# A change to a kernel

A Trainium2 kernel in raw Bass. Each change is traced through the code before it is run; then its result is given, and at the end why.

## The inputs

From the reference program:

~~~python
kernel_name = 'mk_conv_seq_d1_conv_nchw256_r2_398f8d'
_drawn_inputs = setup_inputs
def setup_inputs(seed: int=0):
    np.random.seed(seed)
    _w = jnp.asarray
    def _rec_inputs():
        import jax
        import jax.numpy as jnp
        _gk = jax.random.key(seed)
        x = -0.0002928 + 1 * jax.random.normal(jax.random.fold_in(_gk, 1), (4, 128, 32, 32), jnp.float32)
        return x
    x = _rec_inputs()
    def _L0_conv_setup():
        import jax, jax.numpy as jnp
        import numpy as np
        EPS = 1e-05
        N_GROUPS = 4
        key = jax.random.key(seed)
        ks = jax.random.split(key, 4)
        B, C, H, W = (4, 128, 32, 32)
        x = jax.random.normal(ks[0], (B, C, H, W), dtype=jnp.float32)
        gn_gamma = jnp.ones((C,), dtype=jnp.float32)
        gn_beta = jnp.zeros((C,), dtype=jnp.float32)
        w_qkv = jax.random.normal(ks[1], (3 * C, C), dtype=jnp.float32) / np.sqrt(C)
        b_qkv = jnp.zeros((3 * C,), dtype=jnp.float32)
        w_out = jax.random.normal(ks[2], (C, C), dtype=jnp.float32) / np.sqrt(C)
        b_out = jnp.zeros((C,), dtype=jnp.float32)
        return {'x': x, 'gn_gamma': gn_gamma, 'gn_beta': gn_beta, 'w_qkv': w_qkv, 'b_qkv': b_qkv, 'w_out': w_out, 'b_out': b_out}
    _L0_conv_all = _L0_conv_setup()
    _L0_conv_in = {k: v for k, v in _L0_conv_all.items() if k in ('gn_gamma', 'gn_beta', 'w_qkv', 'b_qkv', 'w_out', 'b_out')}
    del _L0_conv_all
    return {'x': x, 'L0_conv_gn_gamma': _L0_conv_in['gn_gamma'], 'L0_conv_gn_beta': _L0_conv_in['gn_beta'], 'L0_conv_w_qkv': _L0_conv_in['w_qkv'], 'L0_conv_b_qkv': _L0_conv_in['b_qkv'], 'L0_conv_w_out': _L0_conv_in['w_out'], 'L0_conv_b_out': _L0_conv_in['b_out']}
def setup_inputs(seed=0):
    import zlib
    import numpy as np
    out = dict(_drawn_inputs(seed))
    spreads = {'L0_conv_gn_gamma': (1.0, 0.2),
     'L0_conv_gn_beta': (0.0, 0.1),
     'L0_conv_b_qkv': (0.0, 0.1),
     'L0_conv_b_out': (0.0, 0.1)}
    factors = {}
    for name, (base, spread) in spreads.items():
        noise = np.random.default_rng([zlib.crc32(name.encode()), seed]).standard_normal(out[name].shape)
        drawn = base * np.exp(spread * noise) if base else spread * noise
        out[name] = jnp.asarray(drawn.astype(out[name].dtype))
    for name, factor in factors.items():
        out[name] = (out[name] * factor).astype(out[name].dtype)
    return out
~~~

## The kernel

This version passes the check below.

~~~python
import concourse.bass as bass
from concourse import mybir
from contextlib import ExitStack
def attention_kernel(nc, x, gamma, beta, w_qkv, b_qkv, w_out, b_out, out):
    fp32 = mybir.dt.float32
    fp32r = mybir.dt.float32r
    ALU = mybir.AluOpType
    ACT = mybir.ActivationFunctionType
    AX = mybir.AxisListType
    BATCHES, C, H, W = x.shape
    N = H * W
    GROUPS = 4
    CG = C // GROUPS
    EPS = 1e-5
    SCALE = float(C) ** -0.5
    HALF = 512
    HALVES = N // HALF
    BLOCKS = N // 128
    QB = HALF // 128
    KB = HALF // 128
    PAIR = BLOCKS // QB
    PJ = 6
    K0, K1, Q0, Q1, VA, VB = range(PJ)
    RING = 4
    x_v = x.rearrange("b c h w -> b c (h w)")
    out_v = out.rearrange("b c h w -> b c (h w)")
    ctx = ExitStack()
    with ctx:
        def sb(name, shape, dt=fp32):
            return ctx.enter_context(nc.sbuf_tensor(name, shape, dt))
        def ps(name, shape):
            return ctx.enter_context(nc.psum_tensor(name, shape, fp32))
        def sem(name):
            return ctx.enter_context(nc.semaphore(name))
        xs = sb("xs", [C, BATCHES * N])
        wqkv = sb("wqkv", [128, 3, C])
        wout = sb("wout", [128, C])
        vec_rows = sb("vec_rows", [6, C])
        vecs = sb("vecs", [C, 6])
        GAMMA, BETA, BQ, BK, BV, BOUT = (vecs[:, i:i + 1] for i in range(6))
        ident = sb("ident", [128, 128])
        group_mean = sb("group_mean", [128, 128])
        minus_half = sb("minus_half", [128, BATCHES])
        wq_hi, wq_lo = sb("wq_hi", [C, C], fp32r), sb("wq_lo", [C, C], fp32r)
        wk_hi, wk_lo = sb("wk_hi", [C, C], fp32r), sb("wk_lo", [C, C], fp32r)
        wout_t = sb("wout_t", [C, C])
        wv_out = sb("wv_out", [C, C])
        bq_scaled = sb("bq_scaled", [C, 1])
        out_bias = sb("out_bias", [C, 1])
        stats = sb("stats", [C, BATCHES * HALVES, 6])
        mean_var = sb("mean_var", [C, BATCHES, 2])
        dev = sb("dev", [C, BATCHES])
        spread = sb("spread", [C, BATCHES])
        var_eps = sb("var_eps", [C, BATCHES])
        rstd = sb("rstd", [C, BATCHES])
        norm_a = sb("norm_a", [C, BATCHES])
        shift = sb("shift", [C, BATCHES])
        norm_b = sb("norm_b", [C, BATCHES])
        y = sb("y", [C, N])
        y_hi, y_lo = sb("y_hi", [C, N], fp32r), sb("y_lo", [C, N], fp32r)
        y_keys = sb("y_keys", [C, N])
        q_hi, q_lo = sb("q_hi", [C, N], fp32r), sb("q_lo", [C, N], fp32r)
        k_hi, k_lo = sb("k_hi", [C, 2 * N], fp32r), sb("k_lo", [C, 2 * N], fp32r)
        v_hi, v_lo = sb("v_hi", [128, N], fp32r), sb("v_lo", [128, N], fp32r)
        neg_max = sb("neg_max", [128, BLOCKS])
        row_sum = sb("row_sum", [128, BLOCKS])
        inv_sum = sb("inv_sum", [128, BLOCKS])
        probs = sb("probs", [128, RING, N])
        pt_hi = sb("pt_hi", [128, 2, BLOCKS, HALF], fp32r)
        pt_lo = sb("pt_lo", [128, 2, BLOCKS, HALF], fp32r)
        result = sb("result", [C, 2, HALF])
        scores = ps("scores", [128, 2, N])
        turned = ps("turned", [128, 2, HALF])
        mixed = ps("mixed", [C, HALF])
        projected = ps("projected", [128, HALF])
        FIRST_BANK = (projected, mixed, turned[:, 0, :], turned[:, 1, :])
        s_x = [sem(f"x_loaded{b}") for b in range(BATCHES)]
        s_x_half = sem("second_half_of_first_x_loaded")
        s_w = sem("weights_loaded")
        s_vecs = sem("vectors_loaded")
        s_vecs_turned = sem("vectors_turned")
        s_vecs_ready = sem("vectors_ready")
        s_const = sem("constants_made")
        s_step = sem("dve_step")
        s_means = sem("channel_means_ready")
        s_gmean = sem("group_means_ready")
        s_spread = sem("channel_spreads_ready")
        s_gvar = sem("group_variances_ready")
        s_var_eps = sem("variance_eps_ready")
        s_rstd = sem("rstd_ready")
        s_norm = sem("norm_ready")
        s_wt = sem("weights_turned")
        s_wt_hi = sem("weight_heads_ready")
        s_wt_done = sem("weights_evacuated")
        s_y = sem("y_ready")
        s_y_first = sem("half_of_first_y_ready")
        s_y_hi_first = sem("half_of_first_y_head_ready")
        s_y_lo_first = sem("half_of_first_y_tail_ready")
        s_y_hi = sem("y_head_ready")
        s_y_lo = sem("y_tail_ready")
        s_y_keys = sem("y_keys_ready")
        s_pj = sem("projected_ready")
        s_pj_hi = sem("projection_head_ready")
        s_pj_lo = sem("projection_tail_ready")
        s_scores = sem("scores_ready")
        s_max = sem("max_ready")
        s_exp = sem("exp_ready")
        s_inv = sem("inv_sum_ready")
        s_probs = sem("probs_normalised")
        s_turned = sem("probs_turned")
        s_pt_hi = sem("turned_head_ready")
        s_pt_lo = sem("turned_tail_ready")
        s_mixed = sem("mixed_chunk_done")
        s_result = sem("result_ready")
        s_stored = [sem("stored_even"), sem("stored_odd")]
        s_pool = sem("pool_go")
        block_ctx = ctx.enter_context(nc.Block())
        def wait(eng, s, value):
            if isinstance(value, int) and value <= 0:
                return
            eng.wait_ge(s, value)
        @block_ctx.sync
        def _(sp):
            sp.dma_start(xs[:, 0:HALF], x_v[0, :, 0:HALF]).then_inc(s_x[0], 16)
            sp.dma_start(wqkv[:, :, :], w_qkv.rearrange("(t p) c -> p t c", p=128)).then_inc(s_w, 16)
            sp.dma_start(wout[:, :], w_out).then_inc(s_w, 16)
            for b in range(1, BATCHES):
                sp.dma_start(xs[:, b * N:(b + 1) * N], x_v[b]).then_inc(s_x[b], 16)
            def store(b, g):
                sp.wait_ge(s_result, PAIR_GROUPS * b + g + 1)
                sp.dma_start(out_v[b, :, g * HALF:(g + 1) * HALF] if isinstance(b, int) else
                             out_v[bass.ds(b, 1), :, g * HALF:(g + 1) * HALF].rearrange("b c n -> (b c) n"),
                             result[:, g, :]).then_inc(s_stored[g], 16)
            with sp.Fori(0, BATCHES) as b:
                for g in range(PAIR_GROUPS):
                    store(b, g)
            for g in range(PAIR_GROUPS):
                sp.wait_ge(s_stored[g], 16 * BATCHES)
        @block_ctx.gpsimd
        def _(pool):
            pool.memset(ident[:, :], 0.0).then_inc(s_const, 1)
            pool.memset(group_mean[:, :], 0.0).then_inc(s_const, 1)
            pool.memset(minus_half[:, :], -0.5).then_inc(s_const, 1)
            pool.wait_ge(s_const, 3)
            pool.affine_select(out=ident[:, :], in_=ident[:, :], compare_op=ALU.not_equal, fill=1.0,
                               base=0, pattern=[[-1, 128]], channel_multiplier=1).then_inc(s_const, 1)
            for g in range(GROUPS):
                pool.wait_ge(s_const, 4 + g)
                pool.memset(group_mean[g * CG:(g + 1) * CG, g * CG:(g + 1) * CG], 1.0 / CG).then_inc(s_const, 1)
            def rstd_of(lo, hi, n):
                pool.wait_ge(s_var_eps, n)
                pool.tensor_tensor(rstd[:, lo:hi], var_eps[:, lo:hi], minus_half[:, lo:hi],
                                   ALU.pow).then_inc(s_rstd, 1)
            def y_tail(c):
                pool.wait_ge(s_y_hi, c)
                pool.tensor_tensor(y_lo[:, :], y[:, :], y_hi[:, :].bitcast(fp32),
                                   ALU.subtract).then_inc(s_y_lo, 1)
            def normalise(b, i):
                pool.wait_ge(s_inv, BLOCKS * b + i + 1)
                pool.sem_inc(s_pool, 1)
                pool.tensor_scalar(probs[:, i % RING, :], probs[:, i % RING, :], inv_sum[:, i:i + 1], 1.0,
                                   ALU.mult, ALU.mult).then_inc(s_probs, 1)
            rstd_of(0, 1, 1)
            normalise(0, 0)
            normalise(0, 1)
            def steps(b, lo, hi, last=False, first=False):
                for i in range(lo, hi):
                    if i == 3:
                        y_tail(b + 1)
                    if i + 2 < BLOCKS:
                        normalise(b, i + 2)
                    elif not last:
                        normalise(b + 1, i + 2 - BLOCKS)
                    if first and i == 0:
                        rstd_of(1, BATCHES, 2)
            steps(0, 0, QB, first=True)
            with pool.Fori(0, BATCHES - 1) as b:
                steps(b, QB, BLOCKS)
                steps(b + 1, 0, QB)
            steps(BATCHES - 1, QB, BLOCKS, last=True)
        @block_ctx.scalar
        def _(act):
            act.dma_start(xs[:, HALF:N], x_v[0, :, HALF:N]).then_inc(s_x_half, 16)
            row = 0
            for v in (gamma, beta, b_qkv, b_out):
                rows = v.shape[0] // C
                act.dma_start(vec_rows[row:row + rows, :],
                              v.rearrange("(t c) -> t c", c=C)).then_inc(s_vecs, 16)
                row += rows
            def y_head(c):
                act.wait_ge(s_y, c)
                act.wait_ge(s_pj, PJ * c - PJ + Q1 + 1)
                act.activation(y_hi[:, :], y[:, :], ACT.Copy).then_inc(s_y_hi, 1)
            def keep_y(c):
                wait(act, s_y, c)
                if not isinstance(c, int) or c >= 1:
                    act.wait_ge(s_pj, PJ * c)
                act.activation(y_keys[:, :], y[:, :], ACT.Copy).then_inc(s_y_keys, 1)
            def projection_head(c, p, bank=projected):
                act.wait_ge(s_pj, PJ * c + p + 1)
                bank = bank[:, 0:HALF]
                if p in (K0, K1):
                    half = bass.ds(c % 2 * N + (p - K0) * HALF, HALF)
                    act.activation(k_hi[:, half], bank, ACT.Identity, bias=BK).then_inc(s_pj_hi, 1)
                elif p in (Q0, Q1):
                    half = bass.ds((p - Q0) * HALF, HALF)
                    act.activation(q_hi[:, half], bank, ACT.Identity,
                                   bias=bq_scaled[:, :]).then_inc(s_pj_hi, 1)
                else:
                    half = bass.ds((p - VA) * HALF, HALF)
                    act.activation(v_hi[:, half], bank, ACT.Copy).then_inc(s_pj_hi, 1)
            def exponentials(b, i):
                act.wait_ge(s_max, BLOCKS * b + i + 1)
                wait(act, s_turned, 2 * (BLOCKS * b + i - RING + 1))
                act.activation(probs[:, i % RING, :], scores[:, i % 2, :], ACT.Exp,
                               bias=neg_max[:, i:i + 1], accum_out=row_sum[:, i:i + 1]).then_inc(s_exp, 1)
            def turned_heads(b, i):
                g = i // QB
                if i % QB == 0:
                    wait(act, s_mixed, QB * (PAIR_GROUPS * b + g - 1))
                for j in range(2):
                    act.wait_ge(s_turned, 2 * (BLOCKS * b + i) + j + 1)
                    act.activation(pt_hi[:, g, j * KB:(j + 1) * KB, i % QB * 128:(i % QB + 1) * 128],
                                   turned[:, j, :].rearrange("p (k n) -> p k n", k=KB),
                                   ACT.Copy).then_inc(s_pt_hi, 1)
            act.wait_ge(s_wt, 1)
            act.activation(wq_hi[:, :], turned[:, 0, 0:C], ACT.Copy, scale=SCALE).then_inc(s_wt_hi, 1)
            act.wait_ge(s_wt, 2)
            act.activation(wk_hi[:, :], turned[:, 1, 0:C], ACT.Copy).then_inc(s_wt_hi, 1)
            for h in range(HALVES):
                half = slice(h * HALF, (h + 1) * HALF)
                act.wait_ge(s_y_first, h + 1)
                act.activation(y_hi[:, half], y[:, half], ACT.Copy).then_inc(s_y_hi_first, 1)
            act.wait_ge(s_wt_done, 3)
            for p in (K0, K1, Q0, Q1):
                projection_head(0, p, FIRST_BANK[p])
            exponentials(0, 0)
            keep_y(0)
            exponentials(0, 1)
            def steps(b, lo, hi, last=False, first=False):
                for i in range(lo, hi):
                    if i == 4:
                        projection_head(b, VB)
                    if i == 5 and not last:
                        projection_head(b + 1, K1)
                    turned_heads(b, i)
                    if i == 2:
                        projection_head(b, VA)
                    if i in (4, 5, 7) and not last:
                        projection_head(b + 1, {4: K0, 5: Q0, 7: Q1}[i])
                    if i + 2 < BLOCKS:
                        exponentials(b, i + 2)
                    elif not last:
                        exponentials(b + 1, i + 2 - BLOCKS)
                    if i == 2:
                        y_head(b + 1)
                    if i == 6 and not last:
                        keep_y(b + 1)
            steps(0, 0, QB)
            with act.Fori(0, BATCHES - 1) as b:
                steps(b, QB, BLOCKS)
                steps(b + 1, 0, QB)
            steps(BATCHES - 1, QB, BLOCKS, last=True)
        @block_ctx.vector
        def _(dve):
            steps_done = [0]
            def step(ins):
                steps_done[0] += 1
                ins.then_inc(s_step, 1)
            def own_steps():
                dve.wait_ge(s_step, steps_done[0])
            def half_stats(b, h):
                if b > 0:
                    dve.wait_ge(s_x[b], 16)
                else:
                    dve.wait_ge((s_x[0], s_x_half)[h], 16)
                step(dve.bn_stats(stats[:, b * HALVES + h, :],
                                  xs[:, b * N + h * HALF:b * N + (h + 1) * HALF]))
            def channel_stats(lo, hi):
                own_steps()
                for b in range(lo, hi):
                    mm = dve.bn_aggr(mean_var[:, b, :], stats[:, b * HALVES:(b + 1) * HALVES, :]
                                     .rearrange("p a k -> p (a k)"))
                    mm.then_inc(s_means, 1)
            def channel_spreads(lo, hi, n, sums):
                dve.wait_ge(s_gmean, n)
                step(dve.tensor_tensor(dev[:, lo:hi], mean_var[:, lo:hi, 0], sums[:, lo:hi], ALU.subtract))
                own_steps()
                step(dve.tensor_tensor(spread[:, lo:hi], dev[:, lo:hi], dev[:, lo:hi], ALU.mult))
                own_steps()
                dve.tensor_tensor(spread[:, lo:hi], spread[:, lo:hi], mean_var[:, lo:hi, 1],
                                  ALU.add).then_inc(s_spread, 1)
            def variances(lo, hi, n, sums):
                dve.wait_ge(s_gvar, n)
                dve.tensor_scalar(var_eps[:, lo:hi], sums[:, 8 + lo:8 + hi], EPS, None,
                                  ALU.add).then_inc(s_var_eps, 1)
            def coefficients(lo, hi, n, sums):
                dve.wait_ge(s_rstd, n)
                step(dve.tensor_scalar(norm_a[:, lo:hi], rstd[:, lo:hi], GAMMA, None, ALU.mult))
                own_steps()
                step(dve.tensor_tensor(shift[:, lo:hi], norm_a[:, lo:hi], sums[:, lo:hi], ALU.mult))
                own_steps()
                dve.tensor_scalar(norm_b[:, lo:hi], shift[:, lo:hi], -1.0, BETA,
                                  ALU.mult, ALU.add).then_inc(s_norm, 1)
                dve.wait_ge(s_norm, n)
            def normalised(c, source):
                if isinstance(c, int) and c == 1:
                    dve.wait_ge(s_y_lo_first, HALVES)
                else:
                    dve.wait_ge(s_y_lo, c - 1)
                dve.wait_ge(s_y_keys, c)
                dve.tensor_scalar(y[:, :], xs[:, bass.ds(source * N, N)], norm_a[:, bass.ds(source, 1)],
                                  norm_b[:, bass.ds(source, 1)], ALU.mult, ALU.add).then_inc(s_y, 1)
            def projection_tail(c, p, bank=projected):
                dve.wait_ge(s_pj_hi, PJ * c + p + 1)
                bank = bank[:, 0:HALF]
                if p in (K0, K1):
                    half = bass.ds(c % 2 * N + (p - K0) * HALF, HALF)
                    dve.scalar_tensor_tensor(out=k_lo[:, half], in0=bank, scalar=BK,
                                             in1=k_hi[:, half].bitcast(fp32), op0=ALU.add,
                                             op1=ALU.subtract).then_inc(s_pj_lo, 1)
                elif p in (Q0, Q1):
                    half = bass.ds((p - Q0) * HALF, HALF)
                    dve.scalar_tensor_tensor(out=q_lo[:, half], in0=bank, scalar=bq_scaled[:, :],
                                             in1=q_hi[:, half].bitcast(fp32), op0=ALU.add,
                                             op1=ALU.subtract).then_inc(s_pj_lo, 1)
                else:
                    half = bass.ds((p - VA) * HALF, HALF)
                    dve.tensor_tensor(v_lo[:, half], bank, v_hi[:, half].bitcast(fp32),
                                      ALU.subtract).then_inc(s_pj_lo, 1)
            def maximum(b, i):
                dve.wait_ge(s_scores, BLOCKS * b + i + 1)
                dve.tensor_reduce(neg_max[:, i:i + 1], scores[:, i % 2, :], AX.X, ALU.max,
                                  negate=True).then_inc(s_max, 1)
            def inverse_sum(b, i):
                dve.wait_ge(s_exp, BLOCKS * b + i + 1)
                dve.reciprocal(inv_sum[:, i:i + 1], row_sum[:, i:i + 1]).then_inc(s_inv, 1)
            def turned_tails(b, i):
                g = i // QB
                for j in range(2):
                    dve.wait_ge(s_pt_hi, 2 * (BLOCKS * b + i) + j + 1)
                    at = (slice(None), g, slice(j * KB, (j + 1) * KB), slice(i % QB * 128, (i % QB + 1) * 128))
                    dve.tensor_tensor(pt_lo[at], turned[:, j, :].rearrange("p (k n) -> p k n", k=KB),
                                      pt_hi[at].bitcast(fp32), ALU.subtract).then_inc(s_pt_lo, 1)
            def results(b, g):
                group = PAIR_GROUPS * b + g
                dve.wait_ge(s_mixed, QB * (group + 1))
                if not isinstance(b, int) or b >= 1:
                    dve.wait_ge(s_stored[g], 16 * b)
                dve.scalar_tensor_tensor(out=result[:, g, :], in0=mixed[:, :], scalar=out_bias[:, :],
                                         in1=xs[:, bass.ds(b * N + g * HALF, HALF)], op0=ALU.add,
                                         op1=ALU.add).then_inc(s_result, 1)
            half_stats(0, 0)
            half_stats(0, 1)
            channel_stats(0, 1)
            dve.wait_ge(s_vecs_turned, 1)
            dve.tensor_copy(vecs[:, :], scores[:, 0, 0:6]).then_inc(s_vecs_ready, 1)
            channel_spreads(0, 1, 1, projected)
            dve.wait_ge(s_wt_hi, 1)
            dve.scalar_tensor_tensor(out=wq_lo[:, :], in0=turned[:, 0, 0:C], scalar=SCALE,
                                     in1=wq_hi[:, :].bitcast(fp32), op0=ALU.mult,
                                     op1=ALU.subtract).then_inc(s_wt_done, 1)
            variances(0, 1, 1, projected)
            dve.wait_ge(s_wt_hi, 2)
            dve.tensor_tensor(wk_lo[:, :], turned[:, 1, 0:C], wk_hi[:, :].bitcast(fp32),
                              ALU.subtract).then_inc(s_wt_done, 1)
            dve.wait_ge(s_vecs_ready, 1)
            dve.tensor_scalar(bq_scaled[:, :], BQ, SCALE, None, ALU.mult).then_inc(s_wt_done, 1)
            dve.wait_ge(s_wt, 3)
            dve.tensor_copy(wout_t[:, :], mixed[:, 0:C]).then_inc(s_wt_done, 1)
            coefficients(0, 1, 1, projected)
            for h in range(HALVES):
                half = slice(h * HALF, (h + 1) * HALF)
                dve.tensor_scalar(y[:, half], xs[:, half], norm_a[:, 0:1], norm_b[:, 0:1],
                                  ALU.mult, ALU.add).then_inc(s_y_first, 1)
            for h in range(HALVES):
                half = slice(h * HALF, (h + 1) * HALF)
                dve.wait_ge(s_y_hi_first, h + 1)
                dve.tensor_tensor(y_lo[:, half], y[:, half], y_hi[:, half].bitcast(fp32),
                                  ALU.subtract).then_inc(s_y_lo_first, 1)
            half_stats(1, 0)
            projection_tail(0, K0, FIRST_BANK[K0])
            projection_tail(0, K1, FIRST_BANK[K1])
            projection_tail(0, Q0, FIRST_BANK[Q0])
            projection_tail(0, Q1, FIRST_BANK[Q1])
            half_stats(1, 1)
            half_stats(2, 0)
            maximum(0, 0)
            dve.wait_ge(s_wt, 4)
            dve.tensor_copy(wv_out[:, :], scores[:, 1, 0:C]).then_inc(s_wt_done, 1)
            dve.tensor_tensor(out_bias[:, :], scores[:, 1, C:C + 1], BOUT, ALU.add).then_inc(s_wt_done, 1)
            inverse_sum(0, 0)
            half_stats(2, 1)
            maximum(0, 1)
            half_stats(3, 0)
            inverse_sum(0, 1)
            half_stats(3, 1)
            channel_stats(1, BATCHES)
            def steps(b, lo, hi, last=False, first=False):
                for i in range(lo, hi):
                    ahead = (b, i + 2) if i + 2 < BLOCKS else (b + 1, i + 2 - BLOCKS)
                    if i == 4:
                        projection_tail(b, VB)
                    if i == 5 and not last:
                        projection_tail(b + 1, K1)
                    if i + 2 < BLOCKS or not last:
                        maximum(*ahead)
                    turned_tails(b, i)
                    if i == 2:
                        projection_tail(b, VA)
                    if i in (4, 5, 7) and not last:
                        projection_tail(b + 1, {4: K0, 5: Q0, 7: Q1}[i])
                    if i + 2 < BLOCKS or not last:
                        inverse_sum(*ahead)
                    if first and i == 0:
                        channel_spreads(1, BATCHES, 2, mixed)
                        variances(1, BATCHES, 2, mixed)
                    if first and i == 1:
                        coefficients(1, BATCHES, 2, mixed)
                    if i == 2:
                        normalised(b + 1, (b + 1) % BATCHES)
                    if i == 3 and not first:
                        results(b - 1, 1)
                    if i == 7:
                        results(b, 0)
            steps(0, 0, QB, first=True)
            with dve.Fori(0, BATCHES - 1) as b:
                steps(b, QB, BLOCKS)
                steps(b + 1, 0, QB)
            steps(BATCHES - 1, QB, BLOCKS, last=True)
            results(BATCHES - 1, 1)
        @block_ctx.tensor
        def _(pe):
            def group_means(lo, hi, sums):
                pe.wait_ge(s_means, hi)
                pe.matmul(sums[:, lo:hi], group_mean[:, :], mean_var[:, lo:hi, 0],
                          start=True, stop=True).then_inc(s_gmean, 1)
            def group_variances(lo, hi, n, sums):
                pe.wait_ge(s_spread, n)
                pe.matmul(sums[:, 8 + lo:8 + hi], group_mean[:, :], spread[:, lo:hi],
                          start=True, stop=True).then_inc(s_gvar, 1)
            def split_product(to, w_hi, w_lo, m_hi, m_lo):
                pe.matmul(to, w_hi, m_hi, start=True, stop=False)
                pe.matmul(to, w_hi, m_lo, start=False, stop=False)
                return pe.matmul(to, w_lo, m_hi, start=False, stop=True)
            def projection(c, p, bank=projected):
                if bank is projected:
                    wait(pe, s_pj_lo, PJ * c + p)
                if p == K0 and not isinstance(c, int):
                    pe.wait_ge(s_y_lo, c)
                if p in (K0, K1, Q0, Q1):
                    h = (p - K0) % 2
                    w_hi, w_lo = (wk_hi, wk_lo) if p in (K0, K1) else (wq_hi, wq_lo)
                    half = slice(h * HALF, (h + 1) * HALF)
                    mm = split_product(bank[:, 0:HALF], w_hi[:, :], w_lo[:, :], y_hi[:, half], y_lo[:, half])
                else:
                    if p == VA:
                        pe.wait_ge(s_y_keys, c + 1)
                    for j in range(KB):
                        key = ((p - VA) * KB + j) * 128
                        mm = pe.matmul(projected[:, j * 128:(j + 1) * 128], y_keys[:, key:key + 128],
                                       wv_out[:, :], start=True, stop=True)
                mm.then_inc(s_pj, 1)
            def block_scores(b, i):
                if i == 0:
                    pe.wait_ge(s_pj_lo, PJ * b + Q0 + 1)
                if i == QB:
                    pe.wait_ge(s_pj_lo, PJ * b + Q1 + 1)
                wait(pe, s_exp, BLOCKS * b + i - 1)
                query = slice(i * 128, (i + 1) * 128)
                keys = [bass.ds(b % 2 * N + h * HALF, HALF) for h in range(HALVES)]
                to = [scores[:, i % 2, h * HALF:(h + 1) * HALF] for h in range(HALVES)]
                for h in range(HALVES):
                    pe.matmul(to[h], q_hi[:, query], k_hi[:, keys[h]], start=True, stop=False)
                    pe.matmul(to[h], q_hi[:, query], k_lo[:, keys[h]], start=False, stop=False)
                for h in range(HALVES):
                    mm = pe.matmul(to[h], q_lo[:, query], k_hi[:, keys[h]], start=False, stop=True)
                mm.then_inc(s_scores, 1)
            def turn(b, i):
                pe.wait_ge(s_probs, BLOCKS * b + i + 1)
                for j in range(2):
                    wait(pe, s_pt_lo, 2 * (BLOCKS * b + i - 1) + j + 1)
                    for k in range(KB):
                        key = (j * KB + k) * 128
                        mm = pe.transpose(turned[:, j, k * 128:(k + 1) * 128],
                                          probs[:, i % RING, key:key + 128], ident[:, :])
                    mm.then_inc(s_turned, 1)
            def mix(b, g, chunk):
                group = PAIR_GROUPS * b + g
                if chunk == 0:
                    wait(pe, s_result, group)
                if chunk % 2 == 0:
                    pe.wait_ge(s_pt_lo, 2 * (QB * group + QB - 1) + chunk // 2 + 1)
                    if g == 0:
                        pe.wait_ge(s_pj_lo, PJ * b + (VA, VB)[chunk // 2] + 1)
                for k in range(PAIR * chunk, PAIR * (chunk + 1)):
                    channels = slice(k * 128, (k + 1) * 128)
                    pe.matmul(mixed[:, :], v_hi[:, channels], pt_hi[:, g, k, :], start=(k == 0), stop=False)
                    pe.matmul(mixed[:, :], v_hi[:, channels], pt_lo[:, g, k, :], start=False, stop=False)
                    mm = pe.matmul(mixed[:, :], v_lo[:, channels], pt_hi[:, g, k, :], start=False,
                                   stop=(k == BLOCKS - 1))
                mm.then_inc(s_mixed, 1)
            pe.wait_ge(s_const, 4 + GROUPS)
            pe.wait_ge(s_vecs, 64)
            pe.transpose(scores[:, 0, 0:6], vec_rows[:, :], ident[0:6, 0:6]).then_inc(s_vecs_turned, 1)
            group_means(0, 1, projected)
            pe.wait_ge(s_w, 32)
            pe.transpose(turned[:, 0, 0:C], wqkv[:, 0, :], ident[:, :]).then_inc(s_wt, 1)
            pe.transpose(turned[:, 1, 0:C], wqkv[:, 1, :], ident[:, :]).then_inc(s_wt, 1)
            pe.transpose(mixed[:, 0:C], wout[:, :], ident[:, :]).then_inc(s_wt, 1)
            group_variances(0, 1, 1, projected)
            pe.wait_ge(s_norm, 1)
            pe.wait_ge(s_wt_done, 4)
            pe.wait_ge(s_y_lo_first, 1)
            projection(0, K0, FIRST_BANK[K0])
            pe.wait_ge(s_y_lo_first, 2)
            for p in (K1, Q0, Q1):
                projection(0, p, FIRST_BANK[p])
            pe.matmul(scores[:, 1, 0:C], wqkv[:, 2, :], wout_t[:, :], start=True, stop=True)
            pe.matmul(scores[:, 1, C:C + 1], wout_t[:, :], BV, start=True, stop=True).then_inc(s_wt, 1)
            block_scores(0, 0)
            pe.wait_ge(s_wt_done, 6)
            block_scores(0, 1)
            def steps(b, lo, hi, last=False, first=False):
                for i in range(lo, hi):
                    if first and i == 0:
                        group_means(1, BATCHES, mixed)
                    if i + 2 < BLOCKS:
                        block_scores(b, i + 2)
                    elif not last:
                        block_scores(b + 1, i + 2 - BLOCKS)
                    turn(b, i)
                    if first and i == 0:
                        group_variances(1, BATCHES, 2, mixed)
                    if i == 2:
                        projection(b, VA)
                    if i in (4, 5, 7) and not last:
                        projection(b + 1, {4: K0, 5: Q0, 7: Q1}[i])
                    if i >= QB:
                        mix(b, 0, i - QB)
                    elif not first:
                        mix(b - 1, 1, i)
                    if i == 3:
                        projection(b, VB)
                    if i == 4 and not last:
                        projection(b + 1, K1)
            steps(0, 0, QB, first=True)
            with pe.Fori(0, BATCHES - 1) as b:
                steps(b, QB, BLOCKS)
                steps(b + 1, 0, QB)
            steps(BATCHES - 1, QB, BLOCKS, last=True)
            for chunk in range(QB):
                mix(BATCHES - 1, 1, chunk)
PAIR_GROUPS = 2
_INS = ['x', 'L0_conv_gn_gamma', 'L0_conv_gn_beta', 'L0_conv_w_qkv', 'L0_conv_b_qkv', 'L0_conv_w_out',
        'L0_conv_b_out']
def kernel(**inputs):
    import numpy as _np
    import concourse.bacc as _bacc
    from concourse import mybir as _mybir
    from concourse.bass_utils import run_bass_kernel_spmd as _run
    nc = _bacc.Bacc("TRN2", target_bir_lowering=False, num_devices=1)
    arrays, args = {}, []
    for name in _INS:
        a = _np.ascontiguousarray(inputs[name])
        arrays[f"in_{name}_dram"] = a
        args.append(nc.dram_tensor(f"in_{name}_dram", a.shape, _mybir.dt.from_np(a.dtype), kind="ExternalInput").ap())
    shape = inputs['x'].shape
    args.append(nc.dram_tensor("out_0_dram", shape, _mybir.dt.float32, kind="ExternalOutput").ap())
    attention_kernel(nc, *args)
    r = _run(nc, [arrays], core_ids=[0])
    return r.results[0]["out_0_dram"]
~~~

## The check

Each version is built for the chip and then run in the instruction-level simulator with its race detector on. The run must end, and the outputs must be finite and agree with the reference within bounds. A version can fail by a data race, a semaphore race, a deadlock, NaN or inf, wrong values, a read of memory that it has not written, or a refusal by the build. The simulator fills memory that was never written with NaN and refuses most reads of bytes that still belong to an earlier tile.

## Change 1, to the kernel above

~~~diff
--- before.py
+++ after.py
@@ -1,7 +1,7 @@
 import concourse.bass as bass
 from concourse import mybir
 from contextlib import ExitStack
-def attention_kernel(nc, x, gamma, beta, w_qkv, b_qkv, w_out, b_out, out):
+def attention_kernel(nc, x, vectors, weights, out):
     fp32 = mybir.dt.float32
     fp32r = mybir.dt.float32r
     ALU = mybir.AluOpType
@@ -33,17 +33,15 @@
         def sem(name):
             return ctx.enter_context(nc.semaphore(name))
         xs = sb("xs", [C, BATCHES * N])
-        wqkv = sb("wqkv", [128, 3, C])
-        wout = sb("wout", [128, C])
-        vec_rows = sb("vec_rows", [6, C])
         vecs = sb("vecs", [C, 6])
         GAMMA, BETA, BQ, BK, BV, BOUT = (vecs[:, i:i + 1] for i in range(6))
+        ws = sb("ws", [128, 4, C])
+        WQ_T, WK_T, WV, WOUT_T = (ws[:, i, :] for i in range(4))
         ident = sb("ident", [128, 128])
         group_mean = sb("group_mean", [128, 128])
         minus_half = sb("minus_half", [128, BATCHES])
         wq_hi, wq_lo = sb("wq_hi", [C, C], fp32r), sb("wq_lo", [C, C], fp32r)
         wk_hi, wk_lo = sb("wk_hi", [C, C], fp32r), sb("wk_lo", [C, C], fp32r)
-        wout_t = sb("wout_t", [C, C])
         wv_out = sb("wv_out", [C, C])
         bq_scaled = sb("bq_scaled", [C, 1])
         out_bias = sb("out_bias", [C, 1])
@@ -78,8 +76,6 @@
         s_x_half = sem("second_half_of_first_x_loaded")
         s_w = sem("weights_loaded")
         s_vecs = sem("vectors_loaded")
-        s_vecs_turned = sem("vectors_turned")
-        s_vecs_ready = sem("vectors_ready")
         s_const = sem("constants_made")
         s_step = sem("dve_step")
         s_means = sem("channel_means_ready")
@@ -89,9 +85,10 @@
         s_var_eps = sem("variance_eps_ready")
         s_rstd = sem("rstd_ready")
         s_norm = sem("norm_ready")
-        s_wt = sem("weights_turned")
-        s_wt_hi = sem("weight_heads_ready")
-        s_wt_done = sem("weights_evacuated")
+        s_w_hi = sem("weight_heads_ready")
+        s_w_lo = sem("weight_tails_ready")
+        s_wv = sem("folded_weights_ready")
+        s_wv_out = sem("folded_weights_taken")
         s_y = sem("y_ready")
         s_y_first = sem("half_of_first_y_ready")
         s_y_hi_first = sem("half_of_first_y_head_ready")
@@ -122,8 +119,7 @@
         @block_ctx.sync
         def _(sp):
             sp.dma_start(xs[:, 0:HALF], x_v[0, :, 0:HALF]).then_inc(s_x[0], 16)
-            sp.dma_start(wqkv[:, :, :], w_qkv.rearrange("(t p) c -> p t c", p=128)).then_inc(s_w, 16)
-            sp.dma_start(wout[:, :], w_out).then_inc(s_w, 16)
+            sp.dma_start(ws[:, :, :], weights.rearrange("p (t c) -> p t c", t=4)).then_inc(s_w, 16)
             for b in range(1, BATCHES):
                 sp.dma_start(xs[:, b * N:(b + 1) * N], x_v[b]).then_inc(s_x[b], 16)
             def store(b, g):
@@ -171,7 +167,7 @@
                         normalise(b, i + 2)
                     elif not last:
                         normalise(b + 1, i + 2 - BLOCKS)
-                    if first and i == 0:
+                    if first and i == 1:
                         rstd_of(1, BATCHES, 2)
             steps(0, 0, QB, first=True)
             with pool.Fori(0, BATCHES - 1) as b:
@@ -181,18 +177,16 @@
         @block_ctx.scalar
         def _(act):
             act.dma_start(xs[:, HALF:N], x_v[0, :, HALF:N]).then_inc(s_x_half, 16)
-            row = 0
-            for v in (gamma, beta, b_qkv, b_out):
-                rows = v.shape[0] // C
-                act.dma_start(vec_rows[row:row + rows, :],
-                              v.rearrange("(t c) -> t c", c=C)).then_inc(s_vecs, 16)
-                row += rows
+            act.dma_start(vecs[:, :], vectors).then_inc(s_vecs, 16)
             def y_head(c):
                 act.wait_ge(s_y, c)
                 act.wait_ge(s_pj, PJ * c - PJ + Q1 + 1)
                 act.activation(y_hi[:, :], y[:, :], ACT.Copy).then_inc(s_y_hi, 1)
             def keep_y(c):
-                wait(act, s_y, c)
+                if isinstance(c, int):
+                    act.wait_ge(s_y_first, HALVES)
+                else:
+                    act.wait_ge(s_y, c)
                 if not isinstance(c, int) or c >= 1:
                     act.wait_ge(s_pj, PJ * c)
                 act.activation(y_keys[:, :], y[:, :], ACT.Copy).then_inc(s_y_keys, 1)
@@ -223,31 +217,31 @@
                     act.activation(pt_hi[:, g, j * KB:(j + 1) * KB, i % QB * 128:(i % QB + 1) * 128],
                                    turned[:, j, :].rearrange("p (k n) -> p k n", k=KB),
                                    ACT.Copy).then_inc(s_pt_hi, 1)
-            act.wait_ge(s_wt, 1)
-            act.activation(wq_hi[:, :], turned[:, 0, 0:C], ACT.Copy, scale=SCALE).then_inc(s_wt_hi, 1)
-            act.wait_ge(s_wt, 2)
-            act.activation(wk_hi[:, :], turned[:, 1, 0:C], ACT.Copy).then_inc(s_wt_hi, 1)
+            act.wait_ge(s_w, 16)
+            act.activation(wq_hi[:, :], WQ_T, ACT.Copy, scale=SCALE).then_inc(s_w_hi, 1)
+            act.activation(wk_hi[:, :], WK_T, ACT.Copy).then_inc(s_w_hi, 1)
+            act.wait_ge(s_norm, 1)
             for h in range(HALVES):
                 half = slice(h * HALF, (h + 1) * HALF)
-                act.wait_ge(s_y_first, h + 1)
-                act.activation(y_hi[:, half], y[:, half], ACT.Copy).then_inc(s_y_hi_first, 1)
-            act.wait_ge(s_wt_done, 3)
+                act.activation(y_hi[:, half], xs[:, half], ACT.Identity, scale=norm_a[:, 0:1],
+                               bias=norm_b[:, 0:1]).then_inc(s_y_hi_first, 1)
+            act.wait_ge(s_w_lo, 3)
             for p in (K0, K1, Q0, Q1):
                 projection_head(0, p, FIRST_BANK[p])
             exponentials(0, 0)
+            exponentials(0, 1)
             keep_y(0)
-            exponentials(0, 1)
             def steps(b, lo, hi, last=False, first=False):
                 for i in range(lo, hi):
                     if i == 4:
                         projection_head(b, VB)
-                    if i == 5 and not last:
-                        projection_head(b + 1, K1)
+                    if i in (5, 6) and not last:
+                        projection_head(b + 1, {5: K1, 6: Q0}[i])
                     turned_heads(b, i)
                     if i == 2:
                         projection_head(b, VA)
-                    if i in (4, 5, 7) and not last:
-                        projection_head(b + 1, {4: K0, 5: Q0, 7: Q1}[i])
+                    if i in (4, 7) and not last:
+                        projection_head(b + 1, {4: K0, 7: Q1}[i])
                     if i + 2 < BLOCKS:
                         exponentials(b, i + 2)
                     elif not last:
@@ -342,32 +336,28 @@
                     at = (slice(None), g, slice(j * KB, (j + 1) * KB), slice(i % QB * 128, (i % QB + 1) * 128))
                     dve.tensor_tensor(pt_lo[at], turned[:, j, :].rearrange("p (k n) -> p k n", k=KB),
                                       pt_hi[at].bitcast(fp32), ALU.subtract).then_inc(s_pt_lo, 1)
-            def results(b, g):
+            def results(b, g, bank=mixed):
                 group = PAIR_GROUPS * b + g
                 dve.wait_ge(s_mixed, QB * (group + 1))
                 if not isinstance(b, int) or b >= 1:
                     dve.wait_ge(s_stored[g], 16 * b)
-                dve.scalar_tensor_tensor(out=result[:, g, :], in0=mixed[:, :], scalar=out_bias[:, :],
+                dve.scalar_tensor_tensor(out=result[:, g, :], in0=bank[:, :], scalar=out_bias[:, :],
                                          in1=xs[:, bass.ds(b * N + g * HALF, HALF)], op0=ALU.add,
                                          op1=ALU.add).then_inc(s_result, 1)
             half_stats(0, 0)
             half_stats(0, 1)
             channel_stats(0, 1)
-            dve.wait_ge(s_vecs_turned, 1)
-            dve.tensor_copy(vecs[:, :], scores[:, 0, 0:6]).then_inc(s_vecs_ready, 1)
             channel_spreads(0, 1, 1, projected)
-            dve.wait_ge(s_wt_hi, 1)
-            dve.scalar_tensor_tensor(out=wq_lo[:, :], in0=turned[:, 0, 0:C], scalar=SCALE,
+            dve.wait_ge(s_w_hi, 1)
+            dve.scalar_tensor_tensor(out=wq_lo[:, :], in0=WQ_T, scalar=SCALE,
                                      in1=wq_hi[:, :].bitcast(fp32), op0=ALU.mult,
-                                     op1=ALU.subtract).then_inc(s_wt_done, 1)
+                                     op1=ALU.subtract).then_inc(s_w_lo, 1)
             variances(0, 1, 1, projected)
-            dve.wait_ge(s_wt_hi, 2)
-            dve.tensor_tensor(wk_lo[:, :], turned[:, 1, 0:C], wk_hi[:, :].bitcast(fp32),
-                              ALU.subtract).then_inc(s_wt_done, 1)
-            dve.wait_ge(s_vecs_ready, 1)
-            dve.tensor_scalar(bq_scaled[:, :], BQ, SCALE, None, ALU.mult).then_inc(s_wt_done, 1)
-            dve.wait_ge(s_wt, 3)
-            dve.tensor_copy(wout_t[:, :], mixed[:, 0:C]).then_inc(s_wt_done, 1)
+            dve.wait_ge(s_w_hi, 2)
+            dve.tensor_tensor(wk_lo[:, :], WK_T, wk_hi[:, :].bitcast(fp32),
+                              ALU.subtract).then_inc(s_w_lo, 1)
+            dve.wait_ge(s_vecs, 16)
+            dve.tensor_scalar(bq_scaled[:, :], BQ, SCALE, None, ALU.mult).then_inc(s_w_lo, 1)
             coefficients(0, 1, 1, projected)
             for h in range(HALVES):
                 half = slice(h * HALF, (h + 1) * HALF)
@@ -375,20 +365,21 @@
                                   ALU.mult, ALU.add).then_inc(s_y_first, 1)
             for h in range(HALVES):
                 half = slice(h * HALF, (h + 1) * HALF)
+                dve.wait_ge(s_y_first, h + 1)
                 dve.wait_ge(s_y_hi_first, h + 1)
                 dve.tensor_tensor(y_lo[:, half], y[:, half], y_hi[:, half].bitcast(fp32),
                                   ALU.subtract).then_inc(s_y_lo_first, 1)
-            half_stats(1, 0)
+            dve.wait_ge(s_wv, 1)
+            dve.tensor_copy(wv_out[:, :], scores[:, 1, 0:C]).then_inc(s_wv_out, 1)
+            dve.tensor_tensor(out_bias[:, :], scores[:, 1, C:C + 1], BOUT, ALU.add).then_inc(s_wv_out, 1)
             projection_tail(0, K0, FIRST_BANK[K0])
             projection_tail(0, K1, FIRST_BANK[K1])
             projection_tail(0, Q0, FIRST_BANK[Q0])
             projection_tail(0, Q1, FIRST_BANK[Q1])
+            half_stats(1, 0)
             half_stats(1, 1)
+            maximum(0, 0)
             half_stats(2, 0)
-            maximum(0, 0)
-            dve.wait_ge(s_wt, 4)
-            dve.tensor_copy(wv_out[:, :], scores[:, 1, 0:C]).then_inc(s_wt_done, 1)
-            dve.tensor_tensor(out_bias[:, :], scores[:, 1, C:C + 1], BOUT, ALU.add).then_inc(s_wt_done, 1)
             inverse_sum(0, 0)
             half_stats(2, 1)
             maximum(0, 1)
@@ -401,21 +392,26 @@
                     ahead = (b, i + 2) if i + 2 < BLOCKS else (b + 1, i + 2 - BLOCKS)
                     if i == 4:
                         projection_tail(b, VB)
+                    if i == 6 and not last:
+                        projection_tail(b + 1, Q0)
+                        turned_tails(b, i)
+                    if i + 2 < BLOCKS or not last:
+                        maximum(*ahead)
                     if i == 5 and not last:
                         projection_tail(b + 1, K1)
-                    if i + 2 < BLOCKS or not last:
-                        maximum(*ahead)
-                    turned_tails(b, i)
+                    if i != 6 or last:
+                        turned_tails(b, i)
                     if i == 2:
                         projection_tail(b, VA)
-                    if i in (4, 5, 7) and not last:
-                        projection_tail(b + 1, {4: K0, 5: Q0, 7: Q1}[i])
+                    if i in (4, 7) and not last:
+                        projection_tail(b + 1, {4: K0, 7: Q1}[i])
                     if i + 2 < BLOCKS or not last:
                         inverse_sum(*ahead)
                     if first and i == 0:
                         channel_spreads(1, BATCHES, 2, mixed)
+                    if first and i == 1:
                         variances(1, BATCHES, 2, mixed)
-                    if first and i == 1:
+                    if first and i == 2:
                         coefficients(1, BATCHES, 2, mixed)
                     if i == 2:
                         normalised(b + 1, (b + 1) % BATCHES)
@@ -428,7 +424,7 @@
                 steps(b, QB, BLOCKS)
                 steps(b + 1, 0, QB)
             steps(BATCHES - 1, QB, BLOCKS, last=True)
-            results(BATCHES - 1, 1)
+            results(BATCHES - 1, 1, projected)
         @block_ctx.tensor
         def _(pe):
             def group_means(lo, hi, sums):
@@ -485,9 +481,9 @@
                         mm = pe.transpose(turned[:, j, k * 128:(k + 1) * 128],
                                           probs[:, i % RING, key:key + 128], ident[:, :])
                     mm.then_inc(s_turned, 1)
-            def mix(b, g, chunk):
+            def mix(b, g, chunk, bank=mixed):
                 group = PAIR_GROUPS * b + g
-                if chunk == 0:
+                if chunk == 0 and bank is mixed:
                     wait(pe, s_result, group)
                 if chunk % 2 == 0:
                     pe.wait_ge(s_pt_lo, 2 * (QB * group + QB - 1) + chunk // 2 + 1)
@@ -495,78 +491,83 @@
                         pe.wait_ge(s_pj_lo, PJ * b + (VA, VB)[chunk // 2] + 1)
                 for k in range(PAIR * chunk, PAIR * (chunk + 1)):
                     channels = slice(k * 128, (k + 1) * 128)
-                    pe.matmul(mixed[:, :], v_hi[:, channels], pt_hi[:, g, k, :], start=(k == 0), stop=False)
-                    pe.matmul(mixed[:, :], v_hi[:, channels], pt_lo[:, g, k, :], start=False, stop=False)
-                    mm = pe.matmul(mixed[:, :], v_lo[:, channels], pt_hi[:, g, k, :], start=False,
+                    pe.matmul(bank[:, :], v_hi[:, channels], pt_hi[:, g, k, :], start=(k == 0), stop=False)
+                    pe.matmul(bank[:, :], v_hi[:, channels], pt_lo[:, g, k, :], start=False, stop=False)
+                    mm = pe.matmul(bank[:, :], v_lo[:, channels], pt_hi[:, g, k, :], start=False,
                                    stop=(k == BLOCKS - 1))
                 mm.then_inc(s_mixed, 1)
             pe.wait_ge(s_const, 4 + GROUPS)
-            pe.wait_ge(s_vecs, 64)
-            pe.transpose(scores[:, 0, 0:6], vec_rows[:, :], ident[0:6, 0:6]).then_inc(s_vecs_turned, 1)
             group_means(0, 1, projected)
-            pe.wait_ge(s_w, 32)
-            pe.transpose(turned[:, 0, 0:C], wqkv[:, 0, :], ident[:, :]).then_inc(s_wt, 1)
-            pe.transpose(turned[:, 1, 0:C], wqkv[:, 1, :], ident[:, :]).then_inc(s_wt, 1)
-            pe.transpose(mixed[:, 0:C], wout[:, :], ident[:, :]).then_inc(s_wt, 1)
             group_variances(0, 1, 1, projected)
+            pe.wait_ge(s_w, 16)
+            pe.wait_ge(s_vecs, 16)
+            pe.matmul(scores[:, 1, 0:C], WV, WOUT_T, start=True, stop=True)
+            pe.matmul(scores[:, 1, C:C + 1], WOUT_T, BV, start=True, stop=True).then_inc(s_wv, 1)
             pe.wait_ge(s_norm, 1)
-            pe.wait_ge(s_wt_done, 4)
+            pe.wait_ge(s_w_lo, 2)
             pe.wait_ge(s_y_lo_first, 1)
             projection(0, K0, FIRST_BANK[K0])
             pe.wait_ge(s_y_lo_first, 2)
             for p in (K1, Q0, Q1):
                 projection(0, p, FIRST_BANK[p])
-            pe.matmul(scores[:, 1, 0:C], wqkv[:, 2, :], wout_t[:, :], start=True, stop=True)
-            pe.matmul(scores[:, 1, C:C + 1], wout_t[:, :], BV, start=True, stop=True).then_inc(s_wt, 1)
             block_scores(0, 0)
-            pe.wait_ge(s_wt_done, 6)
+            pe.wait_ge(s_wv_out, 2)
             block_scores(0, 1)
             def steps(b, lo, hi, last=False, first=False):
                 for i in range(lo, hi):
+                    scored = (b, i + 2) if i + 2 < BLOCKS else (b + 1, i + 2 - BLOCKS)
+                    ahead = i + 2 < BLOCKS or not last
+                    if i == 6 and not last:
+                        projection(b + 1, Q0)
+                    elif ahead:
+                        block_scores(*scored)
+                    if i == 5 and not last:
+                        projection(b + 1, K1)
+                    turn(b, i)
                     if first and i == 0:
                         group_means(1, BATCHES, mixed)
-                    if i + 2 < BLOCKS:
-                        block_scores(b, i + 2)
-                    elif not last:
-                        block_scores(b + 1, i + 2 - BLOCKS)
-                    turn(b, i)
-                    if first and i == 0:
+                    if first and i == 1:
                         group_variances(1, BATCHES, 2, mixed)
                     if i == 2:
                         projection(b, VA)
-                    if i in (4, 5, 7) and not last:
-                        projection(b + 1, {4: K0, 5: Q0, 7: Q1}[i])
+                    if i in (4, 7) and not last:
+                        projection(b + 1, {4: K0, 7: Q1}[i])
                     if i >= QB:
                         mix(b, 0, i - QB)
                     elif not first:
                         mix(b - 1, 1, i)
+                    if i == 6 and ahead:
+                        block_scores(*scored)
                     if i == 3:
                         projection(b, VB)
-                    if i == 4 and not last:
-                        projection(b + 1, K1)
             steps(0, 0, QB, first=True)
             with pe.Fori(0, BATCHES - 1) as b:
                 steps(b, QB, BLOCKS)
                 steps(b + 1, 0, QB)
             steps(BATCHES - 1, QB, BLOCKS, last=True)
             for chunk in range(QB):
-                mix(BATCHES - 1, 1, chunk)
+                mix(BATCHES - 1, 1, chunk, projected)
 PAIR_GROUPS = 2
-_INS = ['x', 'L0_conv_gn_gamma', 'L0_conv_gn_beta', 'L0_conv_w_qkv', 'L0_conv_b_qkv', 'L0_conv_w_out',
-        'L0_conv_b_out']
+_N = 'L0_conv_'
 def kernel(**inputs):
     import numpy as _np
     import concourse.bacc as _bacc
     from concourse import mybir as _mybir
     from concourse.bass_utils import run_bass_kernel_spmd as _run
+    x = _np.ascontiguousarray(inputs['x'])
+    c = x.shape[1]
+    wq, wk, wv = _np.asarray(inputs[_N + 'w_qkv']).reshape(3, c, c)
+    bq, bk, bv = _np.asarray(inputs[_N + 'b_qkv']).reshape(3, c)
+    vectors = _np.ascontiguousarray(_np.stack(
+        [inputs[_N + 'gn_gamma'], inputs[_N + 'gn_beta'], bq, bk, bv, inputs[_N + 'b_out']], axis=1))
+    weights = _np.ascontiguousarray(_np.concatenate(
+        [wq.T, wk.T, wv, _np.asarray(inputs[_N + 'w_out']).T], axis=1))
     nc = _bacc.Bacc("TRN2", target_bir_lowering=False, num_devices=1)
     arrays, args = {}, []
-    for name in _INS:
-        a = _np.ascontiguousarray(inputs[name])
+    for name, a in (("x", x), ("vectors", vectors), ("weights", weights)):
         arrays[f"in_{name}_dram"] = a
         args.append(nc.dram_tensor(f"in_{name}_dram", a.shape, _mybir.dt.from_np(a.dtype), kind="ExternalInput").ap())
-    shape = inputs['x'].shape
-    args.append(nc.dram_tensor("out_0_dram", shape, _mybir.dt.float32, kind="ExternalOutput").ap())
+    args.append(nc.dram_tensor("out_0_dram", x.shape, _mybir.dt.float32, kind="ExternalOutput").ap())
     attention_kernel(nc, *args)
     r = _run(nc, [arrays], core_ids=[0])
     return r.results[0]["out_0_dram"]
~~~

### Trace

1. The hunks in order.
- Signature: `x, vectors, weights, out`. SBUF loses `wqkv`, `wout`, `vec_rows` and `wout_t`, and gains `ws` [128,4,C] with views WQ_T, WK_T, WV, WOUT_T.
- Semaphores: the `s_wt*` and vector-turn semaphores go; `s_w_hi`, `s_w_lo`, `s_wv` and `s_wv_out` come.
- SP: one weight DMA. Pool: `rstd_of(1..)` moves to i=1.
- ACT: one vector DMA, `keep_y` wait, weight heads from SBUF, first `y_hi` from `xs`, `exponentials(0, 1)` before `keep_y(0)`, Q0 head at i=6.
- DVE: `results` bank, setup order, a new `s_y_first` wait, Q0/K1 tails, statistics steps shifted.
- PE: `mix` bank, setup, K1 at i=5, Q0 at i=6, late `block_scores(b+1,0)`, last group in `projected`.
- Host: packs vectors and weights.

2. Is the host layout right? `wq.T` is [cin, cout], which is what the removed transpose of `wqkv[:, 0, :]` left in `turned`. `wv` stays [cv, cin] and `w_out.T` equals the old `wout_t`. Concatenation gives [128,512], split by "p (t c)". The vector columns are gamma, beta, bq, bk, bv, b_out, matching GAMMA..BOUT. Values agree.

3. Who orders the reads of `ws`? ACT has `wait_ge(s_w, 16)`, one DMA of 16. DVE reads WQ_T after `s_w_hi` 1 and WK_T after `s_w_hi` 2, both raised by ACT behind that wait. PE waits `s_w` 16 itself.

4. Who orders `vecs`? DVE waits `s_vecs` 16 before `bq_scaled`, hence before GAMMA, BETA and BOUT. PE waits 16 before BV. ACT reads BK and `bq_scaled` after `s_w_lo` 3, and the third increment is `bq_scaled`. DVE's own read of `bq_scaled` in the Q0 tail follows `s_pj_hi` 3, which lies behind ACT's wait, so the same-engine read-after-write is covered too.

5. PE now waits only `s_w_lo` 2 before K0. It needs `wq_hi/lo` and `wk_hi/lo`: increments 1 and 2 are the tails, and the heads were waited for by DVE. `bq_scaled` is no PE operand.

6. ACT's new `y_hi` reads `norm_a[:, 0:1]`, `norm_b` and `xs` after `s_norm` 1. `norm_a` completed before DVE's `own_steps`, and `norm_b` carries `s_norm`. Both halves of `xs` were waited for by DVE's `half_stats`. Pointer scale and bias are legal per the Trainium skill's ScalarE page. Can ACT's rounding differ from DVE's `y`? Possibly, as ACT's affine is fused, but `y_lo = y - y_hi` takes up the difference.

7. DVE's `y_lo` needs its own `y`. Without ACT reading `y`, the old chain is gone; the added `dve.wait_ge(s_y_first, h + 1)` restores it. `keep_y(0)` waits `s_y_first` 2. `keep_y(b+1)` in the Fori has a register argument, so it takes `s_y`. No other integer call exists.

8. Setup banks. `projected` column 0 is written by group_means and read by channel_spreads before `s_spread`; then column 8 is written and read after `s_gvar`. coefficients reads column 0 (a start clears bits, not data). K0 rewrites the bank only after `s_norm` 1.
`scores[:, 1, 0:129]` is one bank: PE writes, `s_wv` 1, DVE reads twice, `s_wv_out` 2, then `block_scores(0, 1)`. The second start=True clears only bits and nothing accumulates on the first product. `block_scores(0, 0)` uses other banks.

9. Does setup deadlock? DVE sits at `s_wv` 1 after `y_lo`. PE raises it before waiting for `s_norm` and `s_y_lo_first`; it needs only `s_spread` 1 and DMAs. Heads and tails 1..4 then follow, then scores 0 and 1. DVE's readers of `wv_out` and `out_bias` come much later: PE waited `s_wv_out` 2, and `s_scores` 2 returns that order to DVE at `maximum(0, 1)`.

10. Statistics for batches 1..3 in `mixed`. K1's first product there was consumed before `s_inv` 1, thus before `s_probs` 1 and `turn(0,0)`; group_means now comes after that turn. i=0: `s_means` 4, `s_gmean` 2, DVE writes spread. i=1: PE waits `s_spread` 2 and raises `s_gvar` 2; DVE variances follows inverse_sum(0,3); Pool has finished normalise(0,3), which needs `s_inv` 4, already raised. i=2: DVE coefficients gets `s_rstd` 2, then `normalised(1,1)` runs after it in program order and after its `s_norm` 2 wait. The next PE write of `mixed` is mix(0,0,0), waiting `s_pt_lo` 7, raised by DVE at i=3, past the last read of `mixed`.

11. Projection rotation, b=0. i=4: scores(0,6), turn, K0 (`s_pj_lo` 6), mix chunk 0. i=5: scores(0,7) waits `s_exp` 6; K1 waits `s_pj_lo` 7, the K0 tail at DVE i=4; turn(0,5). ACT: K1 head, turned heads. DVE: maximum(0,7), K1 tail, turned tails. Each need is issued earlier.
i=6: PE Q0 waits `s_pj_lo` 8; turn(0,6); chunk 2 waits `s_pt_lo` 8 and `s_pj_lo` 6; scores(1,0) waits `s_pj_lo` 9 and `s_exp` 7. DVE: Q0 tail (9), tails(0,6), then maximum(1,0). ACT: Q0 head, heads(0,6), exponentials(1,0), keep_y(1) with `s_pj` 6. Had DVE kept maximum first, PE would still be able to reach it, but the chosen order has no cycle either way.
i=7: scores(1,1) waits `s_exp` 8, exp(0,7) from ACT i=5; Q1 waits 9. All three engines count VB, K0, K1, Q0, Q1 in the same order.

12. Does Q0 of b+1 overwrite live queries? `q_hi[0:512]` serves scores(b,0..3) and scores(b,7) is already before it on PE; matmuls complete in order, so `s_pj` covers the reads. Q1 at i=7 follows scores(b,7) too. K goes to the other parity half; its last readers were b-1. `y_hi` is rewritten only after `s_pj` 6(c-1)+4. Middle trips b=1,2 shift each value by 6, 8 or 16.

13. Last batch. i=6: the first branch is false, `ahead` is false, so no scores; DVE uses `if i != 6 or last`, so tails(3,6) is issued once. For i=6 otherwise it is also issued once.

14. Final group in `projected`. Its last product is VB of batch 3; PE had waited `s_pj_lo` 24 in mix(3,0,2), which follows head and tail. Chunk 0 waits `s_pt_lo` 63, chunk 2 waits 64. results(3,0) reads `mixed` at `s_mixed` 28 while PE writes another bank, so dropping the `s_result` wait exposes nothing. results(3,1,projected) waits 32 and `s_stored[1]` 48.

15. No removed name survives in the printed code; SBUF use falls. The riskiest new access is the final `mix` into `projected` without a result wait, closed by `pe.wait_ge(s_pj_lo, PJ * b + (VA, VB)[chunk // 2] + 1)`. The late scores(b+1,0) is next, closed by the matching DVE order. No fault found; the forecast is a pass.

Verdict before the run: it passes the check (chance of passing: 90 in 100).

### Result

The version passed the check.

## Why change 1 passed

A near version failed with a data race:

~~~text
RaceCondition: Single-core race (core 0)
READ(y) without proper synchronization with prior op WRITE(y) which is DVE instruction #14, but this READ is only synchronized with DVE instructions through #13.
Prior Instruction I-519 : DVE TensorScalarPtr wait:S[norm_ready]>=1 out=[dt.float32@y_set:[[1024, 128], [1, 512]]] in=[dt.float32@xs_set:[[4096, 128], [1, 512]], dt.float32@norm_a_set:[[4, 128], [1, 1]], dt.float32@norm_b_set:[[4, 128], [1, 1]]] op0=AluOpType.mult reverse0=False op1=AluOpType.add reverse1=False apply_transpose=False is_tensor_scalar_addr=False is_scalar_tensor_tensor=False is_tensor_tensor_scan=False negate_second_output=False  update:S[half_of_first_y_ready]++1
[cut]
~~~

From that version to this one:

~~~diff
--- before.py
+++ after.py
@@ -366,4 +366,5 @@
             for h in range(HALVES):
                 half = slice(h * HALF, (h + 1) * HALF)
+                dve.wait_ge(s_y_first, h + 1)
                 dve.wait_ge(s_y_hi_first, h + 1)
                 dve.tensor_tensor(y_lo[:, half], y[:, half], y_hi[:, half].bitcast(fp32),
~~~

The riskiest place is the first `y_lo`, which DVE forms from `y[:, half]` that DVE itself has just written. In the kernel before the change, ACT computed `y_hi` from `y` after `act.wait_ge(s_y_first, h + 1)`, so DVE's wait on `s_y_hi_first` also proved that the `y` write had completed. Change 1 makes ACT read `xs`, `norm_a` and `norm_b` behind `act.wait_ge(s_norm, 1)`, so `s_y_hi_first` no longer says anything about `y`. The added `dve.wait_ge(s_y_first, h + 1)` restores the order.

The near version lacks exactly that line. Its message names the write: the DVE TensorScalarPtr into `y` columns 0 to 511 that updates `half_of_first_y_ready`, DVE instruction #14, with the READ(y) synchronised only through #13. The reader is cut from the message; it is likely the first `y_lo` subtraction, since the one differing line guards it.

The deciding rule comes from the message and from the VectorE page: program order on DVE does not make a same-engine read-after-write safe; a semaphore wait does. `keep_y(0)`, the other early reader of `y`, has its own `act.wait_ge(s_y_first, HALVES)`.

The trace in hindsight. The forecast was right. Step 7 decided it: it saw that the chain through ACT was gone and named the added wait, and the near version's race confirms that this line is needed. Step 9 has an incomplete list: "it needs only `s_spread` 1 and DMAs" omits `s_const` 8 and `s_means` 1, both reached earlier without PE. Step 9 also speaks of DVE's readers of `wv_out`; DVE reads only `out_bias`, and `wv_out` is read by PE in `projection`, behind its own wait on `s_wv_out` 2. Step 11 says that PE could still reach `scores(1,0)` had DVE kept the maximum first; that holds only if the maximum stays behind the Q0 tail, since `scores(1,0)` waits for `s_pj_lo` 9, which that tail raises. Ahead of the Q0 tail, `maximum(1,0)` would deadlock. Step 12 says that each value shifts by 6, 8 or 16 per trip; the waits on `s_result` shift by 2, and those on `s_y`, `s_y_hi`, `s_y_lo` and `s_y_keys` by 1. Step 14's "PE had waited `s_pj_lo` 24 in mix(3,0,2)" recounts as 6·3+5+1 = 24, correct. The pass settles the simulator's view of the rotated Q0, K1 and final-bank orders; it settles nothing about the chip.

To carry over. When a change makes another engine compute from the source instead of from a buffer, check whether that engine's semaphore was also the only proof that the buffer's own writer had finished before a same-engine read.
